# A change to a kernel

A Trainium2 kernel in raw Bass for eight cores. Each change is traced through the code before it is run; then its result is given, and at the end why.

## The inputs

From the reference program:

~~~python
kernel_name = 'mk_decoder_preln_d1_seqx_r4_006ba0'
~~~

The reference program's inputs, by name, type and shape, before any split over the cores:

~~~text
x: float32 [32, 128, 512]
ctx_512: float32 [32, 128, 128]
L0_attn_W_in: float32 [512, 1536]
L0_attn_b_in: float32 [1536]
L0_attn_W_out: float32 [512, 512]
L0_attn_b_out: float32 [512]
L0_attn_gamma: float32 [512]
L0_attn_beta: float32 [512]
L0_ffn_W_r: float32 [8, 512]
L0_ffn_b_r: float32 [8]
L0_ffn_W1: float32 [2048, 512]
L0_ffn_b1: float32 [2048]
L0_ffn_W2: float32 [512, 2048]
L0_ffn_b2: float32 [512]
L0_ffn_A1: float32 [8, 8, 512]
L0_ffn_B1: float32 [8, 2048, 8]
L0_ffn_A2: float32 [8, 8, 2048]
L0_ffn_B2: float32 [8, 512, 8]
~~~

## The kernel

This version passes the check below. Parts that the changes do not touch are left out, as marked.

~~~python
from contextlib import ExitStack
import numpy as np
import concourse.bass as bass
from concourse import mybir
F32 = mybir.dt.float32
F16 = mybir.dt.float16
ALU = mybir.AluOpType
ACT = mybir.ActivationFunctionType
AX = mybir.AxisListType
NCORES = 8
P = 128
BATCH, S, D = 32, 128, 512
ROWS = BATCH // NCORES
GB = 2
NG = ROWS // GB
T = GB * S
KC = D // P
F = 2048
FC = F // P
NH, KVH, DH = 32, 8, 16
HPG = NH // KVH
PAIRS = NH // 2
SLOT = 64
NE, R = 8, 8
ER = NE * R
U1W = ER + NE
ROT = D // 2
EPS = 1e-5
SCORE_SCALE = DH ** -0.5
IDENTITY_WEIGHT = 0.5
LORA_SCALE = 2.0
HUGE = 3.0e38
SX = 2.0 ** 6
SW = 2.0 ** 10
# ... lines 35 to 41 left out
N_COLS = sum(COLS.values())
class Signal:
    def __init__(self, sem, per_group, by=1):
        self.sem, self.per_group, self.by = sem, per_group, by
    def count(self, g, k=None):
        k = self.per_group if k is None else k
        return g * (self.per_group * self.by) + k * self.by
class Chain:
    def __init__(self, eng, sig):
        self.eng, self.sig, self.g, self.n = eng, sig, 0, 0
    def begin(self, g):
        self.g, self.n = g, 0
# ... lines 54 to 56 left out
    def link(self, instruction):
        self.step(instruction)
        self.eng.wait_ge(self.sig.sem, self.sig.count(self.g, self.n))
    def end(self):
        assert self.n == self.sig.per_group, (self.sig.sem, self.n)
def build(nc, x_d, keys_d, ctx_d, kconst_d, w_in_d, cols_d, b_kv_d, w_out_d, b_out_d,
          a1r_d, b_r_d, w1t_d, w2t_d, b2_d, b1t_d, a2t_d, b2t_d, rope_d, kd_d, out_d):
    ctx = ExitStack()
    with ctx:
        def sb(name, shape, dt=F32):
            return ctx.enter_context(nc.sbuf_tensor(name, shape, dt))
        def sem(name):
            return ctx.enter_context(nc.semaphore(name))
        def sig(name, per_group, by=1):
            return Signal(sem(name), per_group, by)
# ... lines 72 to 76 left out
        w1 = sb("w1", [P, 2, KC, F], F16)
        a1r = sb("a1r", [P, KC, 2, U1W], F16)
        a2 = sb("a2", [P, FC, 2, ER], F16)
        lb1h = sb("lb1h", [P, F], F16)
        lb1l = sb("lb1l", [P, F], F16)
        lb2h = sb("lb2h", [P, D], F16)
        lb2l = sb("lb2l", [P, D], F16)
        cols = sb("cols", [P, N_COLS])
        edges = np.cumsum([0, *COLS.values()])
        gamma, beta, bq, b1c = (cols[:, int(a):int(b)] for a, b in zip(edges[:-1], edges[1:]))
        bias_rows = sb("bias_rows", [P, 3 * D], F16)
# ... lines 88 to 95 left out
        small = sb("small", [P, 4, GB])
# ... lines 97 to 101 left out
        X = sb("X", [P, NG, GB, D])
        stat = sb("stat", [P, NG, GB, 6])
        mv = sb("mv", [P, NG, 3, GB, 2])
        nrm = sb("nrm", [P, NG, 11, GB])
        XN = sb("XN", [P, GB, D])
        OUT = sb("OUT", [P, GB, D])
        H1, H2 = (OUT[:, i, :].rearrange("p (s t) -> p s t", s=2) for i in range(2))
        xn1 = [XN, OUT]
# ... lines 110 to 116 left out
        KV = [KV0, part_b(2, 2).rearrange("p (b h n) -> p b h n", b=GB, h=2)]
        ffn_scratch = sb("ffn_scratch", [P, 1536])
        bias_stage = ffn_scratch
# ... lines 120 to 169 left out
        u2, us, z2f, z2g = (T2[:, i // 2, (i % 2) * GB * ER:(i % 2 + 1) * GB * ER].rearrange("p (b e) -> p b e", b=GB)
                            for i in range(4))
        z2s = sin[:, 0:GB * ER].bitcast(F16).rearrange("p (b h e) -> p b h e", b=GB, h=2)
# ... lines 173 to 178 left out
        stages += [(0, 0, KC * U1W), (0, KC * U1W, D), (0, KC * U1W + D, FC * ER)]
        stages += [(i, 0, 2048) for i in range(KC)]
        banks = [ctx.enter_context(nc.psum_tensor(f"bank{i}", [P, 512], F32)) for i in range(8)]
        FB, UB, AB = banks[0:2], banks[2], banks[3:8]
# ... lines 183 to 185 left out
        TURN_B = [[FB[0], FB[1]], [FB[0], FB[1]]]
        KV_B = [[[AB[3], AB[4]], [UB, AB[0]]], [[FB[0], FB[1]], [UB, AB[0]]]]
        Q_B = [[AB[1], AB[2]], [FB[0], FB[1]]]
        A_B = [AB[3], UB]
# ... lines 190 to 195 stand in the diff
        s_w_out = sem("w_out_loaded")
        s_rows = sem("row_constants_loaded")
        s_const = sem("constants_made")
        s_stage = [sem(f"stage{i}_loaded") for i in range(len(stages))]
# ... lines 200 to 207 left out
        x_in = [sem(f"x{g}_loaded") for g in range(NG)]
# ... lines 209 to 211 left out
        norm1 = sig("norm1_ready", 1)
# ... lines 213 to 215 left out
        xnT_ps = sig("xnT_in_psum", GB)
        xg_rdy = sig("xnT_with_gamma_and_beta", GB)
# ... lines 218 to 264 left out
        rho_rdy = sig("rho_ready", 2 * GB)
        zz_rdy = sig("z_parts_ready", 1)
        zT_ps = sig("zT_in_psum", 1)
        zT_rdy = sig("zT_ready", 1)
# ... lines 269 to 275 stand in the diff
        dve_x = sig("vector_step_x", 29 - GB)
        pool_n1 = sig("pool_step_norm1", NORM_STEPS)
        pool_l1 = sig("pool_step_l1", 2 * GB)
        pool_x = sig("pool_step_x", 2 * GB)
# ... lines 280 to 300 left out
        w1_v = w1t_d.rearrange("(k p) n -> p k n", p=P)
        w2_v = w2t_d.rearrange("(c p) n -> p c n", p=P)
        pieces = []
        for k in range(KC):
# ... lines 305 to 324 stand in the diff
            v = places[place][0:rows, first:first + int(np.prod(shape))]
            return v.rearrange("p (a n) -> p a n", a=shape[0]) if len(shape) == 2 else v
        def stage_count(i):
            return 16 * sum(len(pieces[j][0]) for j in range(i + 1) if slot_of[j] == slot_of[i])
        def split_before(i):
            place, first, n = stages[slot_of[i]]
            return max((j + 1 for j in range(i) for q, f, m in [stages[slot_of[j]]]
                        if q == place and f < first + n and first < f + m), default=0)
        def wait_split(eng, n):
            eng.wait_ge(s_lo, n)
        block = ctx.enter_context(nc.Block())
        @block.sync
        def _(sp):
            def load_piece(i):
                if i >= BEFORE_W2:
                    sp.wait_ge(x1_rdy.sem, x1_rdy.count(NG - 1))
                if split_before(i):
                    wait_split(sp, split_before(i))
                for (r0, r1), src in pieces[i][0]:
                    sp.dma_start(staged(i)[r0:r1], src).then_inc(s_stage[slot_of[i]], 16)
            def spread_keys(g):
                for a in range(2):
                    for i, part in enumerate((0, 0, 1)):
                        at = a * SLOT + i * DH
                        sp.dma_start(kx[at:at + DH, :, :, a, :],
                                     kd_d[part, g * GB:(g + 1) * GB].rearrange("b (g d) t -> d b g t", d=DH)).then_inc(kx_in.sem, 16)
            def store_max(g, b):
                sp.wait_ge(mT_rdy.sem, mT_rdy.count(g, b + 1))
                for a in range(2):
# ... lines 354 to 375 stand in the diff
            sp.dma_start(kd_d.rearrange("a b n t -> n a b t"), khl[:, :, :, :]).then_inc(s_kd, 16)
            sp.dma_start(vst[:, :, :], ctx_d[0:GB].rearrange("b t n -> t b n")).then_inc(v_in.sem, 16)
            sp.wait_ge(s_const, N_CONST)
            for a in range(2):
                at = a * SLOT + 3 * DH
# ... lines 381 to 391 stand in the diff
            spread_keys(1)
            for i in range(BEFORE_W2, n_pieces):
                load_piece(i)
            for b in range(GB):
                store_max(1, b)
            for g in range(NG):
                for b in range(GB):
                    sp.wait_ge(out_rdy.sem, out_rdy.count(g, b + 1))
                    sp.dma_start(out_d[g * GB + b], OUT[:, b, :]).then_inc(out_st.sem, 16)
# ... lines 401 to 406 stand in the diff
            pool.memset(idb[:, :], 0.0).then_inc(s_pconst, 1)
            pool.wait_ge(s_pconst, N_PCONST - 2)
            for m in (idf, idb):
# ... lines 410 to 412 left out
            n1, l1, xc = Chain(pool, pool_n1), Chain(pool, pool_l1), Chain(pool, pool_x)
            def rsqrt(chain, dst, src, scratch):
                n = src.shape[-1]
                chain.link(pool.tensor_tensor(scratch, src, small[:, 0, 0:n], ALU.add))
                return pool.tensor_tensor(dst, scratch, small[:, 1, 0:n], ALU.pow)
            def norm_scales(g):
                n1.begin(g)
# ... lines 420 to 429 stand in the diff
                pool.tensor_tensor(n[:, 6, :], n[:, 0, :], ones[:, 0:GB], ALU.add).then_inc(base1.sem, 1)
                n1.end()
            def token_weights(g, b):
                w = wn[:, g, b:b + 1]
                pool.wait_ge(norms.sem, norms.count(g, 2 * (b + 1)))
                l1.link(pool.tensor_tensor(w, ss[:, g, b, 0:1], ss[:, g, b, 1:2], ALU.mult))
                l1.link(pool.tensor_tensor(w, w, small[:, 1, 0:1], ALU.pow))
                pool.tensor_tensor(w, w, small[:, 3, 0:1], ALU.mult).then_inc(wn_rdy.sem, 1)
            def query_norm(g, b):
                pool.wait_ge(stats2.sem, stats2.count(g, b + 1))
                rsqrt(xc, nrm[:, g, 8, b:b + 1], mv[:, g, 1, b, 1:2], nrm[:, g, 7, b:b + 1]).then_inc(norm2.sem, 1)
# ... lines 441 to 447 left out
            def ffn_norm(g, b):
                pool.wait_ge(stats3.sem, stats3.count(g, b + 1))
                rsqrt(xc, nrm[:, g, 9, b:b + 1], mv[:, g, 2, b, 1:2], nrm[:, g, 10, b:b + 1]).then_inc(norm3.sem, 1)
# ... lines 451 to 456 left out
            pool.wait_ge(s_const, N_CONST)
# ... lines 458 to 469 left out
            l1.end()
# ... lines 471 to 475 left out
            xc.end()
            xc.begin(1)
# ... lines 478 to 486 left out
            xc.end()
            for c in range(FC):
                low_weighted(1, c)
        @block.scalar
# ... lines 491 to 498 stand in the diff
            def scale_xn(g, b):
                act.wait_ge(xnT_ps.sem, xnT_ps.count(g, b + 1))
                for k in range(KC):
                    cs = slice(k * P, (k + 1) * P)
                    last = act.activation(xn1[g][:, b, cs], TURN_B[g][b][:, cs], ACT.Identity, scale=gamma[:, k:k + 1], bias=beta[:, k:k + 1])
                last.then_inc(xg_rdy.sem, 1)
            def make_base(g):
                act.wait_ge(base1.sem, base1.count(g))
                act.wait_ge(pool_n1.sem, pool_n1.count(g))
                for b in range(GB):
                    act.wait_ge(xn_rdy.sem, xn_rdy.count(g, b + 1))
                    act.activation(X[:, g, b, :], X[:, g, b, :], ACT.Identity, scale=nrm[:, g, 6, b:b + 1], bias=nrm[:, g, 5, b:b + 1]).then_inc(base_rdy.sem, 1)
            def high_xn(g, b):
                act.wait_ge(xg_rdy.sem, xg_rdy.count(g, b + 1))
                act.activation(xnT[g][:, 0, :, b * S:(b + 1) * S], xn1[g][:, b, :].rearrange("p (k t) -> p k t", k=KC), ACT.Copy, scale=SX).then_inc(xn_hi.sem, 1)
            def kv_norms(g, b):
                act.wait_ge(kv_ps.sem, kv_ps.count(g, b + 1))
                act.activation(KV[g][:, b, 1, ROT:], KV_B[g][b][0][:, ROT:], ACT.Copy).then_inc(k_kept.sem, 1)
                for o in range(2):
                    if o:
                        act.wait_ge(v_turned.sem, v_turned.count(g, b + 1))
                    act.activation(junk[g], KV_B[g][b][o][:, :], ACT.Square, scale=1.0 / (SX * SW), accum_out=ss[:, g, b, o:o + 1]).then_inc(norms.sem, 1)
                    act.wait_ge(norms.sem, norms.count(g, 2 * b + o + 1))
            def scale_q(g, b):
                act.wait_ge(a_rdy.sem, a_rdy.count(g, b + 1))
                act.wait_ge(q_ps.sem, q_ps.count(g, 2 if g else b + 1))
                for c in range(KC):
                    src = Q_B[g][c // 2][:, (c % 2) * T + b * S:(c % 2) * T + (b + 1) * S]
                    act.activation(QA[g][:, b, c, :], src, ACT.Identity,
                                   scale=acol[:, g, b, c:c + 1], bias=bqa[:, g, b, c:c + 1]).then_inc(qa_rdy.sem, 1)
            def high_keys():
                act.wait_ge(s_kc, 16)
                act.activation(khl[:, 0], keys[:, :, :], ACT.Copy, scale=SQ).then_inc(s_khi, 1)
# ... lines 532 to 536 left out
            def high_query(g, b):
                act.wait_ge(q2_rdy.sem, q2_rdy.count(g, b + 1))
                if g:
                    act.wait_ge(qxT_ps.sem, qxT_ps.count(0))
                    act.wait_ge(h3T_ps.sem, h3T_ps.count(0))
                act.activation(Qx[b].rearrange("p h (s e) -> p h s e", e=DH)[:, :, 0:3:2, :],
                               Q2[:, b, :].rearrange("p (h e) -> p h e", h=NH).unsqueeze(2).to_broadcast([P, NH, 2, DH]), ACT.Copy, scale=SQ).then_inc(qx_hi.sem, 1)
            def second_queries(g, b):
                act.wait_ge(qxT_ps.sem, qxT_ps.count(g, 2 * b + 2))
                src = AB[2][:, :].bitcast(F16).rearrange("p (q t) -> p q t", t=P)
                act.activation(QxT[g][b][:, PAIRS // 2:, :], src, ACT.Copy).then_inc(qxT_b.sem, 1)
            def exps(g, b, u):
# ... lines 549 to 553 left out
                act.activation(ex[n % RING], AB[1 + u % 2][:, :], ACT.Exp, scale=SCORE_SCALE / (SQ * SQ), bias=lnsa[:, :]).then_inc(ex_rdy.sem, 1)
            def high_exp(g, b, u):
# ... lines 556 to 559 left out
                act.activation(exh[n % RING], ex[n % RING], ACT.Copy).then_inc(ex_hi_a.sem, 1)
            def high_h3(g, b):
                act.wait_ge(h3T_ps.sem, h3T_ps.count(g, b + 1))
                act.activation(h3T[:, 0, :, b * S:(b + 1) * S], AB[b][:, :].rearrange("p (k t) -> p k t", k=KC), ACT.Copy, scale=SX).then_inc(h3_hi.sem, 1)
# ... lines 564 to 568 left out
            def gelu(g, c, out, product, done, read):
# ... lines 570 to 572 left out
                act.activation(out[:, c % 2, :], HB[g][c][:, 0:T], ACT.Gelu_apprx_tanh, bias=b1c[:, c:c + 1], scale=1.0 / (SX * SW)).then_inc(done.sem, 1)
            def high_hidden(g, c):
                act.wait_ge(t2_rdy.sem, t2_rdy.count(g, c + 1))
                if c >= 2:
                    act.wait_ge(u2_used.sem, u2_used.count(g, c - 1))
                act.activation(t2s[:, c % 2, 0, :], T2[:, c % 2, :], ACT.Copy).then_inc(t2_hi.sem, 1)
                act.wait_ge(hs_rdy.sem, hs_rdy.count(g, c + 1))
# ... lines 580 to 632 stand in the diff
            for c in range(FC + 2):
                if c < FC:
                    gelu(0, c, H1, f1_ps, h1_rdy, hs_rdy)
                if c < GB:
                    high_query(1, c)
# ... lines 638 to 641 left out
                if c in (3, 5):
                    second_queries(1, c // 2 - 1)
                if c in (2, 4):
                    high_values(1, c // 2 - 1)
                if c in W2_HIGH:
                    high_weights(BEFORE_W2 + W2_HIGH.index(c))
# ... lines 648 to 664 left out
        def _(dve):
            dve.memset(ones[:, :], 1.0).then_inc(s_const, 1)
            dve.memset(unit16[:, :], SU).then_inc(s_const, 1)
            dve.memset(vx[:, :, :, DH:DH + 1], SQ).then_inc(s_const, 1)
            dve.memset(lnsa[:, :], float(np.log(SA))).then_inc(s_const, 1)
            dve.memset(bias_rows[:, :], 0.0).then_inc(s_const, 1)
            dve.memset(kx[:, :, :, :, :], 0.0).then_inc(s_const, 1)
            dve.memset(Qx[0], 0.0).then_inc(s_const, 1)
            for e in range(NE):
                dve.memset(descend[:, e:e + 1], float(NE - e)).then_inc(s_const, 1)
            dve.wait_ge(s_cols, 16)
            dve.wait_ge(s_const, N_CONST)
            l1, xc, ff, turned = Chain(dve, dve_l1), Chain(dve, dve_x), Chain(dve, dve_ff), Chain(dve, dve_rot)
            def low_weights(i, part=0, parts=1):
                loads, shape, hi, lo, scale = pieces[i]
                rows, n = lo.shape[0], shape[0] // parts
                cs = slice(part * n, (part + 1) * n)
                dve.wait_ge(s_hi, i + 1)
                low = dve.scalar_tensor_tensor(lo[:, cs], staged(i, rows)[:, cs], scale, hi[0:rows, cs], ALU.mult, ALU.subtract)
                if part == parts - 1:
                    low.then_inc(s_lo, 1)
            def low_keys():
                dve.wait_ge(s_khi, 1)
                dve.scalar_tensor_tensor(khl[:, 1], keys[:, :, :], SQ, khl[:, 0], ALU.mult, ALU.subtract).then_inc(s_klo, 1)
# ... lines 689 to 695 stand in the diff
                    stats(st1, g, 0, b, stats1)
            def norm_x(g):
# ... lines 698 to 709 stand in the diff
                dve.wait_ge(kv_ps.sem, kv_ps.count(g, b + 1))
                by_cos, by_sin = rot[b][:, 0], rot[b][:, 1]
                def turn_half(h):
                    half = KV_B[g][b][h]
                    turned.step(dve.tensor_tensor(by_cos[:, h], half[:, 0:ROT], cos, ALU.mult))
                    for o in range(2):
                        turned.step(dve.tensor_tensor(by_sin[:, h, o::2], half[:, 1 - o:ROT:2], sin[:, o::2], ALU.mult))
                turn_half(1)
                dve.wait_ge(turned.sig.sem, turned.sig.count(g, turned.n))
                dve.memset(fence[:, 0:1], 0.0).then_inc(v_turned.sem, 1)
                dve.wait_ge(norms.sem, norms.count(g, 2 * b + 1))
                turn_half(0)
                dve.wait_ge(turned.sig.sem, turned.sig.count(g, turned.n))
                turned.step(dve.tensor_tensor(by_cos, by_cos, by_sin, ALU.add))
                dve.wait_ge(norms.sem, norms.count(g, 2 * b + 2))
                dve.tensor_tensor(KV[g][:, b, 0, ROT:], KV_B[g][b][1][:, ROT:], KV[g][:, b, 1, ROT:], ALU.mult).then_inc(kv_used.sem, 1)
                dve.wait_ge(turned.sig.sem, turned.sig.count(g, turned.n))
                dve.wait_ge(kv_used.sem, kv_used.count(g, b + 1))
                dve.tensor_tensor(KV[g][:, b, 0, 0:ROT], by_cos[:, 0, :], by_cos[:, 1, :], ALU.mult).then_inc(pr_rdy.sem, 1)
            def make_a(g, b):
                dve.wait_ge(a_ps.sem, a_ps.count(g, b + 1))
                sums = A_B[g][:, b * KC:(b + 1) * KC]
                l1.link(dve.tensor_scalar(acol[:, g, b, :], sums, IDENTITY_WEIGHT, None, ALU.add))
                dve.scalar_tensor_tensor(bqa[:, g, b, :], acol[:, g, b, :], SX * SW, bq, ALU.mult, ALU.mult).then_inc(a_rdy.sem, 1)
            def make_x1(g, b):
                dve.wait_ge(y_ps.sem, y_ps.count(g, b + 1))
                dve.wait_ge(base_rdy.sem, base_rdy.count(g, b + 1))
                dve.scalar_tensor_tensor(X[:, g, b, :], Y_B[g][b][:, :], 1.0 / (SX * SW), X[:, g, b, :], ALU.mult, ALU.add).then_inc(x1_rdy.sem, 1)
            def stats_x1(g, b):
                dve.wait_ge(x1_rdy.sem, x1_rdy.count(g, b + 1))
                stats(st2, g, 1, b, stats2)
            def make_query(g, b):
                dve.wait_ge(norm2.sem, norm2.count(g, b + 1))
                dve.tensor_scalar(Q2[:, b, :], X[:, g, b, :], mv[:, g, 1, b, 0:1], nrm[:, g, 8, b:b + 1], ALU.subtract, ALU.mult).then_inc(q2_rdy.sem, 1)
# ... lines 744 to 747 left out
            def low_query(g, b):
                if g:
                    dve.wait_ge(qxT_ps.sem, qxT_ps.count(0))
                    dve.wait_ge(h3T_ps.sem, h3T_ps.count(0))
                if b:
                    xc.link(dve.memset(Qx[b][:, :, 3 * DH:SLOT], 0.0))
                dve.wait_ge(qx_hi.sem, qx_hi.count(g, b + 1))
                dve.scalar_tensor_tensor(Qx[b][:, :, DH:2 * DH], Q2[:, b, :].rearrange("p (h e) -> p h e", h=NH), SQ, Qx[b][:, :, 0:DH], ALU.mult, ALU.subtract).then_inc(qx_lo.sem, 1)
            def first_queries(g, b):
                dve.wait_ge(qxT_ps.sem, qxT_ps.count(g, 2 * b + 1))
                src = AB[1][:, :].bitcast(F16).rearrange("p (q t) -> p q t", t=P)
                dve.tensor_copy(QxT[g][b][:, 0:PAIRS // 2, :], src).then_inc(qxT_a.sem, 1)
# ... lines 760 to 842 left out
            def weigh_hidden(g, c):
# ... lines 844 to 853 left out
                dve.scalar_tensor_tensor(HS[:, s, :], H1[:, s, :], SH, T2[:, s, :], ALU.mult, ALU.add).then_inc(hs_rdy.sem, 1)
# ... lines 855 to 857 left out
            def adapter_out(g):
# ... lines 859 to 861 left out
                ff.link(dve.tensor_reduce(T2[:, 0, :].rearrange("p (b e) -> p b e", e=ER).unsqueeze(3),
                                          UBv.rearrange("p b h e -> p b e h"), AX.X, ALU.add))
# ... lines 864 to 866 left out
                ff.link(masked(z2f[:, :, :], us[:, :, :], 2))
                ff.link(masked(z2g[:, :, :], u2[:, :, :], 5))
                ff.link(dve.tensor_tensor(z2f[:, :, :], z2f[:, :, :], z2g[:, :, :], ALU.add))
                ff.link(dve.tensor_scalar(z2s[:, :, 0, :], z2f[:, :, :], 1.0 / SW, None, ALU.mult))
                dve.scalar_tensor_tensor(z2s[:, :, 1, :], z2f[:, :, :], 1.0 / SW, z2s[:, :, 0, :], ALU.mult, ALU.subtract).then_inc(z2_rdy.sem, 1)
# ... lines 872 to 874 left out
            def add_b2(g, b):
                dve.scalar_tensor_tensor(X[:, g, b, :], b2b[:, :], both[:, b:b + 1], X[:, g, b, :], ALU.mult, ALU.add).then_inc(b2_added.sem, 1)
            def output(g, b, bank):
                dve.wait_ge(yf_ps.sem, yf_ps.count(g, b + 1))
                dve.wait_ge(b2_added.sem, b2_added.count(g, b + 1))
                dve.scalar_tensor_tensor(OUT[:, b, :], bank[:, :], w1st[:, b:b + 1], X[:, g, b, :], ALU.mult, ALU.add).then_inc(out_rdy.sem, 1)
            def end_row(g, b, h):
# ... lines 882 to 963 stand in the diff
                if n == 13:
                    make_h3(0, 0)
                if n == 15:
# ... lines 967 to 971 left out
            make_x1(1, 0)
# ... lines 973 to 975 left out
            make_x1(1, 1)
            st2.end()
            st2.begin(1)
            for b in range(GB):
                stats_x1(1, b)
            st2.end()
# ... lines 982 to 984 left out
            xc.end()
# ... lines 986 to 1057 left out
        def _(pe):
# ... lines 1059 to 1065 left out
            def turn(src, b, bank, src_count, done):
                pe.wait_ge(*src_count)
                for k in range(KC):
                    last = pe.transpose(bank[:, k * P:(k + 1) * P], src[:, b, k * P:(k + 1) * P], idf[:, :])
# ... lines 1070 to 1084 left out
            def project_kv(g, b, half):
                if half == 0:
                    pe.wait_ge(xn_lo.sem, xn_lo.count(g, b + 1))
                    if (g, b) == (1, 0):
                        pe.wait_ge(xg_rdy.sem, xg_rdy.count(1))
# ... lines 1090 to 1092 left out
                bs = slice(b * S, (b + 1) * S)
# ... lines 1094 to 1101 left out
                if half == 1:
                    pe.wait_ge(s_bias_lo, 1)
                    for h in range(2):
                        last = mm(out[h][:, :], unit16[:, :], bias_rows[:, h * D:(h + 1) * D], start=False, stop=True, skip_group_check=True)
                    last.then_inc(kv_ps.sem, 1)
            def project_q(g, c, ts):
                for k in range(KC):
                    for xp, wp in PASSES:
                        last = mm(Q_B[g][c // 2][:, (c % 2) * T + ts.start:(c % 2) * T + ts.stop], w_in[:, wp, k, c * P:(c + 1) * P], xnT[g][:, xp, k, ts],
# ... lines 1111 to 1117 stand in the diff
                    last = project_q(0, c, slice(b * S, (b + 1) * S))
                last.then_inc(q_ps.sem, 1)
            def group_q(c):
                if c == 0:
                    kv_free(1, 0)
                last = project_q(1, c, slice(0, T))
                if c % 2 == 1:
                    last.then_inc(q_ps.sem, 1)
            def sum_tokens(g, b):
                if b:
                    pe.wait_ge(a_rdy.sem, a_rdy.count(g, b))
                else:
                    kv_free(g, 1 if g else 0)
                pe.wait_ge(pr_rdy.sem, pr_rdy.count(g, b + 1))
                pe.wait_ge(wn_rdy.sem, wn_rdy.count(g, b + 1))
                for c in range(KC):
                    col = b * KC + c
                    last = mm(A_B[g][:, col:col + 1], KV[g][:, b, 0, c * P:(c + 1) * P], wn[:, g, b:b + 1], start=True, stop=True)
                last.then_inc(a_ps.sem, 1)
            def project_y(g, b, chunks):
                if chunks[0] == 0:
                    pe.wait_ge(qa_rdy.sem, qa_rdy.count(g, KC * (b + 1)))
                    if g == 0:
                        pe.wait_ge(s_w_out, 16)
                        if b:
                            pe.wait_ge(a_rdy.sem, a_rdy.count(0))
                    else:
                        pe.wait_ge(qa_rdy.sem, qa_rdy.count(1))
                for c in chunks:
                    mm(Y_B[g][b][:, :], QA[g][:, b, c, :], w_out[:, c, :], start=(c == 0), stop=False, skip_group_check=True)
                if chunks[-1] == KC - 1:
                    mm(Y_B[g][b][:, :], unit16[:, :], bias_rows[:, 2 * D:], start=False, stop=True, skip_group_check=True).then_inc(y_ps.sem, 1)
            def turn_queries(g, b):
                pe.wait_ge(qx_lo.sem, qx_lo.count(g, b + 1))
                pe.wait_ge(qx_hi.sem, qx_hi.count(g, b + 1))
                if b:
                    pe.wait_ge(qxT_a.sem, qxT_a.count(g, b))
                    pe.wait_ge(qxT_b.sem, qxT_b.count(g, b))
                elif g == 0:
                    pe.wait_ge(qa_rdy.sem, qa_rdy.count(0))
                else:
                    pe.wait_ge(rhoB_rdy.sem, rhoB_rdy.count(0))
                for q in range(PAIRS):
                    dst = AB[1 + q // 8][:, :].bitcast(F16)[:, (q % 8) * P:(q % 8 + 1) * P]
                    last = pe.transpose(dst, Qx[b][:, 2 * q:2 * q + 2, :].rearrange("p h e -> p (h e)"), idb[:, :])
                    if q % 8 == 7:
                        last.then_inc(qxT_ps.sem, 1)
# ... lines 1165 to 1169 left out
            def scores_for_max(g, b, u):
# ... lines 1171 to 1184 left out
                for q in range(2):
                    last = mm(bank[:, q * 2 * P:(q + 1) * 2 * P], QxT[g][b][:, 2 * u + q, :],
                              kx[:, b, u, :, :].rearrange("p h t -> p (h t)"), start=True, stop=True)
                last.then_inc(sc_ps.sem, 1)
            def shifted_scores(g, b, u):
# ... lines 1190 to 1196 left out
                for a in range(2):
                    last = mm(AB[1 + u % 2][:, a * 2 * P:(a + 1) * 2 * P], kx[:, b, u, a, :],
                              QxT[g][b][:, 2 * u:2 * u + 2, :].rearrange("p q t -> p (q t)"), start=True, stop=True)
                last.then_inc(st_ps.sem, 1)
            def weigh_values(g, b, u):
# ... lines 1202 to 1211 left out
                for a in range(2):
                    for q in range(2):
                        at = (HPG * (u % 4) + 2 * q + a) * (DH + 1)
                        out = AB[3 + u // 4][:, at:at + DH + 1]
                        cs = slice((a * 2 + q) * P, (a * 2 + q + 1) * P)
# ... lines 1217 to 1219 left out
                        last = mm(out, lo, vx[:, b, u, 0:DH + 1], start=False, stop=True, skip_group_check=True)
                last.then_inc(pv_done.sem, 1)
            def adapter_and_router(g, b):
# ... lines 1223 to 1225 left out
                for k in range(KC):
                    mm(AB[0][:, at:at + 2 * U1W], h3T[:, 0, k, bs], a1r[:, k, :, :].rearrange("p h w -> p (h w)"),
                       start=(k == 0), stop=False, skip_group_check=True)
                    last = mm(AB[0][:, at:at + U1W], h3T[:, 1, k, bs], a1r[:, k, 0, :], start=False, stop=(k == KC - 1), skip_group_check=True)
                last.then_inc(u1_ps.sem, 1)
            def turn_routing(g):
                pe.wait_ge(zz_rdy.sem, zz_rdy.count(g))
                for k in range(2):
                    for b in range(GB):
                        dst = AB[0][:, 0:T].bitcast(F16)[:, (k * GB + b) * S:(k * GB + b + 1) * S]
                        last = pe.transpose(dst, zz[:, b, k].rearrange("p h e -> p (h e)"), idb[:, :])
                last.then_inc(zT_ps.sem, 1)
                pe.wait_ge(drho_rdy.sem, drho_rdy.count(g))
                for b in range(GB):
                    last = mm(AB[1][:, b * S:(b + 1) * S], ones[:, :], drho[:, b, :], start=True, stop=True)
                last.then_inc(rho_ps.sem, 1)
            def hidden(g, c):
# ... lines 1243 to 1251 left out
                cs = slice(c * P, (c + 1) * P)
# ... lines 1253 to 1256 left out
            def adapter_in(g, c, k):
                cs = slice(c * P, (c + 1) * P)
# ... lines 1259 to 1271 left out
            def second_down(g, c):
                pe.wait_ge(t2_lo.sem, t2_lo.count(g, c + 1))
                pe.wait_ge(t2_hi.sem, t2_hi.count(g, c + 1))
                for b in range(GB):
                    bs = slice(b * S, (b + 1) * S)
                    last = down(c, b * 2 * ER, t2s[:, c % 2, 0, bs], t2s[:, c % 2, 1, bs], c == 0 and b == 0)
                last.then_inc(u2_used.sem, 1)
            def sum_down(g, c):
                pe.wait_ge(hs_lo.sem, hs_lo.count(g, c + 1))
                pe.wait_ge(hs_hi.sem, hs_hi.count(g, c + 1))
                for b in range(GB):
                    bs = slice(b * S, (b + 1) * S)
                    last = down(c, (2 + b) * 2 * ER, hs[:, 0, c, bs], hs[:, 1, c, bs], False)
# ... lines 1285 to 1304 left out
            def turn_z2(g):
                pe.wait_ge(z2_rdy.sem, z2_rdy.count(g))
                for b in range(GB):
                    dst = UB[:, 0:GB * S // 2].bitcast(F16)[:, b * S:(b + 1) * S]
                    last = pe.transpose(dst, z2s[:, b].rearrange("p h e -> p (h e)"), idb[:, :])
                last.then_inc(z2T_ps.sem, 1)
# ... lines 1311 to 1315 left out
            pe.wait_ge(s_const, N_CONST)
# ... lines 1317 to 1320 left out
            project_kv(0, 0, 0)
            project_kv(0, 0, 1)
            row_q(0)
            turn_xn(1, 0)
            turn_xn(1, 1)
            project_kv(0, 1, 0)
            sum_tokens(0, 0)
# ... lines 1328 to 1366 stand in the diff
            turn_h3(0, 1)
            adapter_and_router(0, 1)
            for c in range(AHEAD):
                hidden(0, c)
# ... lines 1371 to 1380 left out
            for c in range(FC + 2):
                at = divmod(2 * (c - 4), KVH)
                if AHEAD + 3 <= c < FC:
                    hidden(0, c)
                if 4 <= c < 12:
                    scores_for_max(1, *at)
# ... lines 1387 to 1455 left out
                sum_down(1, c)
            for c in range(FC - 2, FC):
                width_out_last(1, c)
# ... lines 1459 to 1465 stand in the diff
N_ROWS = 2
W2_HIGH = (2, 4, 6, 8)
W2_LOW = (3, 4, 6, 12, 13, 14, 15, 16)
W2_BESIDE = (2, (0, 1, 1, 1, 1, 1, 1, 1, 1, 1, 1, 1, 1, 1, 1, 1, 0, 0, 0, 0), 6, 4)
PER_CORE = ("x", "keys", "ctx")
def kernel(**inputs):
# ... lines 1472 to 1481 left out
    feeds = [
# ... lines 1483 to 1486 left out
        ("cols", np.concatenate([columns(a["L0_attn_gamma"]), columns(a["L0_attn_beta"]), columns(a["L0_attn_b_in"][:D]),
# ... lines 1488 to 1501 left out
    for name, v in feeds:
# ... lines 1503 to 1506 left out
        args.append(nc.dram_tensor(f"in_{name}", one.shape, mybir.dt.from_np(one.dtype), kind="ExternalInput").ap())
    args.append(nc.dram_tensor("keys_split", (2, ROWS, P, S), F16, kind="Internal").ap())
    args.append(nc.dram_tensor("out_x", (ROWS, S, D), F32, kind="ExternalOutput").ap())
# ... lines 1510 to 1512 left out
~~~

## The check

Each version is built for the chip and then run in the instruction-level simulator with its race detector on. The run must end, and the outputs must be finite and agree with the reference within bounds. A version can fail by a data race, a semaphore race, a deadlock, NaN or inf, wrong values, a read of memory that it has not written, or a refusal by the build. The simulator fills memory that was never written with NaN and refuses most reads of bytes that still belong to an earlier tile.

## Change 1, to the kernel above

~~~diff
--- before.py
+++ after.py
@@ -190,6 +190,7 @@
         Y_B = [[AB[4], AB[3]], [FB[0], FB[1]]]
         s_cols = sem("columns_loaded")
         s_rope = sem("rope_loaded")
+        s_stage_zero = sem("bias_stage_cleared")
         s_bias = sem("bias_rows_loaded")
         s_bias_hi = sem("bias_high_made")
         s_bias_lo = sem("bias_low_made")
@@ -269,7 +270,7 @@
         drho_rdy = sig("rho_diagonal_ready", GB)
         rho_ps = sig("rho_rows_in_psum", 1)
         rhoB_rdy = sig("rho_rows_ready", 1)
-        dve_s1 = sig("vector_step_stats1", GB)
+        dve_s1 = sig("vector_step_stats1", 2 * GB)
         dve_l1 = sig("vector_step_l1", GB)
         dve_rot = sig("vector_step_rotation", 7 * GB)
         dve_s2 = sig("vector_step_stats2", GB)
@@ -305,20 +306,20 @@
             pieces.append(([((0, P), w_in_v[:, k, D:])], (2 * D,), w_in[:, 0, k, D:], w_in[:, 1, k, D:], SW))
         for k in range(KC):
             pieces.append(([((0, P), w_in_v[:, k, 0:D])], (D,), w_in[:, 0, k, 0:D], w_in[:, 1, k, 0:D], SW))
+        for k in range(KC):
+            pieces.append(([((0, P), w1_v[:, k, :])], (F,), w1[:, 0, k, :], w1[:, 1, k, :], SW))
         pieces.append(([((0, P), a1r_d.rearrange("(k p) n -> p k n", p=P))], (KC, U1W), a1r[:, :, 0, :], a1r[:, :, 1, :], SW))
+        pieces.append(([((0, ER), b1t_d), ((ER, P), b1t_d)], (F,), lb1h[:, :], lb1l[:, :], LORA_SCALE * SW))
         pieces.append(([((0, ER), b2t_d), ((ER, P), b2t_d)], (D,), lb2h[:, :], lb2l[:, :], LORA_SCALE * SW))
         pieces.append(([((0, P), a2t_d.rearrange("(c p) n -> p c n", p=P))], (FC, ER), a2[:, :, 0, :], a2[:, :, 1, :], SW))
-        pieces.append(([((0, ER), b1t_d), ((ER, P), b1t_d)], (F,), lb1h[:, :], lb1l[:, :], LORA_SCALE * SW))
-        for k in range(KC):
-            pieces.append(([((0, P), w1_v[:, k, :])], (F,), w1[:, 0, k, :], w1[:, 1, k, :], SW))
         for k in range(KC):
             pieces.append(([((0, P), w2_v[:, 4 * k:4 * k + 4, :])], (4, D), w2[:, 0, 4 * k:4 * k + 4, :], w2[:, 1, 4 * k:4 * k + 4, :], SW))
         n_pieces = len(pieces)
-        A1R = 2 * KC
-        B1T = A1R + 3
-        W1 = A1R + 4
+        W1 = 2 * KC
+        A1R = W1 + KC
+        B1T = A1R + 1
         BEFORE_W2 = n_pieces - KC
-        slot_of = [0, 1, 2, 3, 5, 6, 7, 8, 9, 10, 11, 4, 13, 12, 13, 12, 14, 15, 4, 14]
+        slot_of = [0, 1, 2, 3, 5, 6, 7, 8, 13, 12, 4, 13, 9, 4, 10, 11, 14, 15, 4, 14]
         def staged(i, rows=P):
             shape = pieces[i][1]
             place, first, _ = stages[slot_of[i]]
@@ -354,22 +355,24 @@
                     for i in range(2):
                         at = a * SLOT + 3 * DH + i
                         sp.dma_start(QxT[g][b][at:at + 1, :, :], mT[a * PAIRS:(a + 1) * PAIRS, b, i, :]).then_inc(mT_in[b].sem, 16)
+            sp.dma_start(X[:, 0, :, :], x_d[0:GB].rearrange("b s d -> s b d")).then_inc(x_in[0], 16)
+            sp.dma_start(cols[:, :], cols_d).then_inc(s_cols, 16)
+            load_piece(0)
+            sp.wait_ge(s_stage_zero, 1)
             for at in (0, 32):
                 sp.dma_start(bias_stage[at:at + 1, 0:2 * D], b_kv_d.unsqueeze(0)).then_inc(s_bias, 16)
                 sp.dma_start(bias_stage[at:at + 1, 2 * D:], b_out_d.unsqueeze(0)).then_inc(s_bias, 16)
-            sp.dma_start(cols[:, :], cols_d).then_inc(s_cols, 16)
-            sp.dma_start(X[:, 0, :, :], x_d[0:GB].rearrange("b s d -> s b d")).then_inc(x_in[0], 16)
-            for i in range(KC):
+            for i in range(1, KC):
                 load_piece(i)
             sp.dma_start(X[:, 1, :, :], x_d[GB:2 * GB].rearrange("b s d -> s b d")).then_inc(x_in[1], 16)
             sp.dma_start(rope[:, :, :], rope_d).then_inc(s_rope, 16)
-            for i in range(KC, A1R):
+            for i in range(KC, W1):
                 load_piece(i)
             sp.dma_start(w_out[:, :, :], w_out_d.rearrange("(k p) n -> p k n", p=P)).then_inc(s_w_out, 16)
             sp.dma_start(keys[:, :, :], keys_d.rearrange("b n t -> n b t")).then_inc(s_kc, 16)
             sp.dma_start(b2b[:, :], b2_d.partition_broadcast(P)).then_inc(s_rows, 16)
             sp.dma_start(brb[:, :], b_r_d.partition_broadcast(P)).then_inc(s_rows, 16)
-            for i in range(A1R, W1 + 1):
+            for i in range(W1, W1 + 3):
                 load_piece(i)
             sp.wait_ge(s_khi, 1)
             sp.wait_ge(s_klo, 1)
@@ -381,11 +384,13 @@
                 sp.dma_start(kx[at:at + DH, :, :, a, :], kconst_d).then_inc(s_kconst, 16)
             sp.wait_ge(s_kd, 16)
             spread_keys(0)
-            load_piece(W1 + 1)
+            load_piece(W1 + 3)
+            load_piece(A1R)
+            for i in (A1R + 2, A1R + 3):
+                load_piece(i)
             store_max(0, 0)
-            load_piece(W1 + 2)
+            load_piece(B1T)
             store_max(0, 1)
-            load_piece(W1 + 3)
             sp.wait_ge(v_lo.sem, v_lo.count(0))
             sp.dma_start(vst[:, :, :], ctx_d[GB:2 * GB].rearrange("b t n -> t b n")).then_inc(v_in.sem, 16)
             sp.wait_ge(st_ps.sem, st_ps.count(0))
@@ -401,6 +406,7 @@
             sp.wait_ge(out_st.sem, out_st.count(NG - 1))
         @block.gpsimd
         def _(pool):
+            pool.memset(bias_stage[0:64, :], 0.0).then_inc(s_stage_zero, 1)
             for i, v in enumerate((EPS, -0.5, -1.0, (1.0 - IDENTITY_WEIGHT) / (SX * SW) ** 2)):
                 pool.memset(small[:, i, :], v).then_inc(s_pconst, 1)
             pool.memset(idf[:, :], 0.0).then_inc(s_pconst, 1)
@@ -420,10 +426,8 @@
                 pool.wait_ge(stats1.sem, stats1.count(g))
                 mean, var = mv[:, g, 0, :, 0], mv[:, g, 0, :, 1]
                 n = nrm[:, g]
+                pool.tensor_tensor(n[:, 4, :], n[:, 3, :], small[:, 1, :], ALU.pow).then_inc(norm1.sem, 1)
                 n1.link(pool.tensor_tensor(n[:, 7, :], var, small[:, 0, :], ALU.add))
-                n1.link(pool.tensor_tensor(n[:, 2, :], n[:, 7, :], small[:, 0, :], ALU.mult))
-                n1.link(pool.tensor_tensor(n[:, 3, :], n[:, 2, :], var, ALU.add))
-                pool.tensor_tensor(n[:, 4, :], n[:, 3, :], small[:, 1, :], ALU.pow).then_inc(norm1.sem, 1)
                 n1.link(pool.tensor_tensor(n[:, 0, :], n[:, 7, :], small[:, 1, :], ALU.pow))
                 n1.link(pool.tensor_tensor(n[:, 1, :], n[:, 0, :], mean, ALU.mult))
                 n1.step(pool.tensor_tensor(n[:, 5, :], n[:, 1, :], small[:, 2, :], ALU.mult))
@@ -491,8 +495,7 @@
         def _(act):
             act.wait_ge(s_bias, 16 * 4)
             act.wait_ge(s_const, N_CONST)
-            for at in (0, 32):
-                act.activation(bias_rows[at:at + 1, :], bias_stage[at:at + 1, :], ACT.Copy, scale=SX).then_inc(s_bias_hi, 1)
+            act.activation(bias_rows[0:64, :], bias_stage[0:64, :], ACT.Copy, scale=SX).then_inc(s_bias_hi, 1)
             def high_weights(i):
                 act.wait_ge(s_stage[slot_of[i]], stage_count(i))
                 act.activation(pieces[i][2], staged(i), ACT.Copy, scale=pieces[i][4]).then_inc(s_hi, 1)
@@ -580,53 +583,45 @@
                 act.activation(hs[:, 0, c, :], HS[:, c % 2, :], ACT.Copy).then_inc(hs_hi.sem, 1)
             high_weights(0)
             high_weights(1)
-            act.wait_ge(s_cols, 16)
-            scale_xn(0, 0)
             high_xn(0, 0)
-            for i in range(2, KC):
+            high_weights(2)
+            high_xn(0, 1)
+            for i in range(3, W1):
                 high_weights(i)
-            scale_xn(0, 1)
-            high_xn(0, 1)
-            for i in range(KC, A1R):
-                high_weights(i)
+            kv_norms(0, 0)
+            wait_split(act, W1)
             scale_xn(1, 0)
-            kv_norms(0, 0)
-            wait_split(act, A1R)
             high_xn(1, 0)
+            make_base(0)
+            scale_q(0, 0)
+            kv_norms(0, 1)
             scale_xn(1, 1)
             high_xn(1, 1)
-            scale_q(0, 0)
-            kv_norms(0, 1)
-            make_base(0)
             high_keys()
-            for i in range(A1R, A1R + 2):
-                high_weights(i)
+            high_weights(W1)
+            high_query(0, 0)
             scale_q(0, 1)
-            high_weights(A1R + 2)
-            act.wait_ge(s_const, N_CONST)
-            high_query(0, 0)
+            second_queries(0, 0)
+            high_weights(W1 + 1)
+            high_query(0, 1)
+            high_weights(W1 + 2)
+            second_queries(0, 1)
             kv_norms(1, 0)
-            make_base(1)
-            second_queries(0, 0)
-            high_query(0, 1)
-            high_weights(B1T)
-            high_weights(W1)
-            kv_norms(1, 1)
-            second_queries(0, 1)
             high_values(0, 0)
             high_values(0, 1)
-            high_weights(W1 + 1)
-            high_weights(W1 + 2)
+            high_weights(W1 + 3)
             for n in range(GB * KVH):
                 exps(0, *divmod(n, KVH))
                 if n % 2:
                     high_exp(0, *divmod(n - 1, KVH))
                 if n == 0:
-                    scale_q(1, 0)
-                if n == 5:
-                    high_weights(W1 + 3)
-                if n == 3:
-                    scale_q(1, 1)
+                    kv_norms(1, 1)
+                if n in (1, 4, 6, 8):
+                    high_weights(A1R + (1, 4, 6, 8).index(n))
+                if n in (11, 13):
+                    scale_q(1, n // 2 - 5)
+                if n == 9:
+                    make_base(1)
             high_h3(0, 0)
             high_h3(0, 1)
             router_exps(0)
@@ -689,7 +684,12 @@
             def stats(chain, g, norm, b, sig_):
                 chain.link(dve.bn_stats(stat[:, g, b, :], X[:, g, b, :]))
                 dve.memset(fence[:, 0:1], 0.0)
-                dve.bn_aggr(mv[:, g, norm, b, :], stat[:, g, b, :]).then_inc(sig_.sem, 1)
+                aggr = dve.bn_aggr(mv[:, g, norm, b, :], stat[:, g, b, :])
+                if norm:
+                    aggr.then_inc(sig_.sem, 1)
+                else:
+                    chain.link(aggr)
+                    dve.tensor_scalar(nrm[:, g, 3, b:b + 1], mv[:, g, 0, b, 1:2], 1.0 + EPS, EPS * EPS, ALU.mult, ALU.add).then_inc(sig_.sem, 1)
             def stats_x(g):
                 dve.wait_ge(x_in[g], 16)
                 for b in range(GB):
@@ -698,12 +698,18 @@
                 dve.wait_ge(norm1.sem, norm1.count(g))
                 for b in range(GB):
                     dve.tensor_scalar(xn1[g][:, b, :], X[:, g, b, :], mv[:, g, 0, b, 0:1], nrm[:, g, 4, b:b + 1], ALU.subtract, ALU.mult).then_inc(xn_rdy.sem, 1)
+            def scale_first_xn(b):
+                dve.wait_ge(xnT_ps.sem, xnT_ps.count(0, b + 1))
+                for k in range(KC):
+                    cs = slice(k * P, (k + 1) * P)
+                    last = dve.tensor_scalar(xn1[0][:, b, cs], TURN_B[0][b][:, cs], gamma[:, k:k + 1], beta[:, k:k + 1], ALU.mult, ALU.add)
+                last.then_inc(xg_rdy.sem, 1)
             def low_xn(g, b):
                 dve.wait_ge(xn_hi.sem, xn_hi.count(g, b + 1))
                 bs = slice(b * S, (b + 1) * S)
                 dve.scalar_tensor_tensor(xnT[g][:, 1, :, bs], xn1[g][:, b, :].rearrange("p (k t) -> p k t", k=KC), SX, xnT[g][:, 0, :, bs], ALU.mult, ALU.subtract).then_inc(xn_lo.sem, 1)
             def low_bias():
-                dve.wait_ge(s_bias_hi, 2)
+                dve.wait_ge(s_bias_hi, 1)
                 dve.scalar_tensor_tensor(bias_rows[32:33, :], bias_stage[32:33, :], SX, bias_rows[32:33, :], ALU.mult, ALU.subtract).then_inc(s_bias_lo, 1)
             def multiply_kv(g, b):
                 dve.wait_ge(s_rope, 16)
@@ -882,82 +888,83 @@
                 divide_values(g, b, h)
                 add_attention(g, b, h)
             st1, st2 = Chain(dve, dve_s1), Chain(dve, dve_s2)
-            low_bias()
             st1.begin(0)
             st2.begin(0)
             stats_x(0)
             st1.end()
+            norm_x(0)
             low_weights(0)
-            norm_x(0)
+            scale_first_xn(0)
             low_weights(1)
+            low_xn(0, 0)
+            scale_first_xn(1)
+            low_weights(2)
+            low_xn(0, 1)
+            low_weights(3)
+            low_bias()
             st1.begin(1)
             stats_x(1)
             st1.end()
-            low_xn(0, 0)
-            for i in range(2, KC):
-                low_weights(i)
-            low_xn(0, 1)
             norm_x(1)
-            for i in range(KC, A1R):
+            for i in range(KC, W1):
                 low_weights(i)
             l1.begin(0)
             turned.begin(0)
             multiply_kv(0, 0)
             low_xn(1, 0)
             make_a(0, 0)
-            low_xn(1, 1)
             multiply_kv(0, 1)
             turned.end()
+            low_xn(1, 1)
             low_keys()
-            for i in range(A1R, A1R + 2):
-                low_weights(i)
+            low_weights(W1)
+            xc.begin(0)
+            make_x1(0, 0)
+            stats_x1(0, 0)
+            make_query(0, 0)
+            low_query(0, 0)
             make_a(0, 1)
             l1.end()
             l1.begin(1)
             turned.begin(1)
-            xc.begin(0)
-            make_x1(0, 0)
-            stats_x1(0, 0)
-            low_weights(A1R + 2)
-            make_query(0, 0)
+            first_queries(0, 0)
+            low_weights(W1 + 1)
             make_x1(0, 1)
             stats_x1(0, 1)
-            low_query(0, 0)
-            multiply_kv(1, 0)
-            make_query(0, 1)
-            first_queries(0, 0)
-            low_query(0, 1)
             for u in range(KVH):
                 take_max(0, 0, u)
                 if u == 1:
-                    low_weights(B1T)
+                    make_query(0, 1)
+                if u == 3:
+                    low_query(0, 1)
                 if u == 4:
+                    low_weights(W1 + 2)
+                if u == 6:
                     first_queries(0, 1)
-            multiply_kv(1, 1)
-            turned.end()
+            multiply_kv(1, 0)
             for u in range(KVH):
                 take_max(0, 1, u)
                 if u == 1:
                     split_max(0, 0)
                 if u in (2, 3):
                     low_values(0, u - 2)
-                if u == 4:
-                    make_a(1, 0)
-                    low_weights(W1)
-                if u == 6:
-                    make_a(1, 1)
-            l1.end()
             split_max(0, 1)
-            low_weights(W1 + 1)
+            low_weights(W1 + 3)
             for n in range(GB * KVH):
                 if n % 2:
                     split_exp(0, *divmod(n, KVH))
                 if n == 7:
                     end_row(0, 0, 0)
-                if n == 2:
-                    low_weights(W1 + 2)
-                if n == 10:
-                    low_weights(W1 + 3)
+                if n == 0:
+                    multiply_kv(1, 1)
+                    turned.end()
+                if n in (2, 4, 6, 8):
+                    low_weights(A1R + n // 2 - 1)
+                if n == 5:
+                    make_a(1, 0)
+                if n == 9:
+                    make_a(1, 1)
+                    l1.end()
                 if n == 11:
                     end_row(0, 0, 1)
                     stats_x2(0, 0)
@@ -1111,7 +1118,7 @@
                                   start=(k == 0 and (xp, wp) == PASSES[0]), stop=(k == KC - 1 and (xp, wp) == PASSES[-1]), skip_group_check=True)
                 return last
             def row_q(b):
-                wait_split(pe, A1R)
+                wait_split(pe, W1)
                 if b:
                     pe.wait_ge(qa_rdy.sem, qa_rdy.count(0, KC))
                 for c in range(KC):
@@ -1328,39 +1335,35 @@
             project_kv(0, 1, 1)
             project_y(0, 0, range(KC))
             row_q(1)
+            sum_tokens(0, 1)
+            turn_queries(0, 0)
             project_kv(1, 0, 0)
-            sum_tokens(0, 1)
-            project_kv(1, 0, 1)
             project_y(0, 1, range(KC))
-            turn_queries(0, 0)
-            project_kv(1, 1, 0)
             for u in range(KVH):
                 scores_for_max(0, 0, u)
                 if u == 1:
-                    project_kv(1, 1, 1)
-                if u == 3:
+                    project_kv(1, 0, 1)
+                if u == 4:
                     turn_queries(0, 1)
-                if u in (4, 6):
-                    group_q(u // 2 - 2)
-            sum_tokens(1, 0)
             for u in range(KVH):
                 scores_for_max(0, 1, u)
                 if u == 1:
                     turn_max(0, 0)
-                if u in (1, 3):
-                    group_q(2 + u // 2)
-                if u == 5:
-                    sum_tokens(1, 1)
+                if u in (2, 5):
+                    project_kv(1, 1, u // 3)
             turn_max(0, 1)
             for n in range(GB * KVH + LAG):
                 if n < GB * KVH:
                     shifted_scores(0, *divmod(n, KVH))
                 if n >= LAG:
                     weigh_values(0, *divmod(n - LAG, KVH))
-                if 12 <= n < 12 + KC:
-                    project_y(1, 0, [n - 12])
+                if n in (2, 4, 6, 8):
+                    group_q(n // 2 - 1)
+                if n in (5, 9):
+                    sum_tokens(1, n // 8)
                 if n == 17:
                     turn_h3(0, 0)
+            project_y(1, 0, range(KC))
             project_y(1, 1, range(KC))
             wait_split(pe, A1R + 1)
             adapter_and_router(0, 0)
@@ -1459,7 +1462,7 @@
             turn_z2(1)
             for b in range(GB):
                 adapter_up(1, b, YL[b])
-NORM_STEPS = 6
+NORM_STEPS = 4
 WARM_UP = (90, 36, 16, 24)
 N_PCONST = 8
 N_CONST = 7 + NE
~~~

### Trace

1. Inventory, in diff order.
 - Sync: new `s_stage_zero`. `dve_s1` goes to `2 * GB` = 4.
 - Pieces: new order is w_in 0–7, w1 8–11, a1r 12, b1 13, b2 14, a2 15, w2 16–19. Constants are W1=8, A1R=12, B1T=13, with a new `slot_of`.
 - SP: x and cols load first. The bias DMAs follow `s_stage_zero`. Pieces 8, 9, 10, then 11, 12, 14, 15, then 13.
 - Pool: clears `bias_stage[0:64]`. `norm_scales` loses two links.
 - ACT: one 64-row bias copy. The first two `scale_xn` calls leave, and the rest is reordered.
 - DVE: `stats` computes `nrm` row 3, `scale_first_xn` is new, and the rest is reordered.
 - PE: the group 1 projections move later (FB, UB, AB0). `NORM_STEPS = 4`.

2. Norm arithmetic. The old steps gave n7=var+EPS, n2=n7·EPS, n3=n2+var, which is var(1+EPS)+EPS². The new `tensor_scalar(... 1.0 + EPS, EPS * EPS, ALU.mult, ALU.add)` gives the same value into row 3. It reads `mv` right after `chain.link(aggr)`, which waits for completion, so the stale same-engine read that the Trainium skill's VectorE page warns of does not arise. Two links for each of two rows make 4, matching `2 * GB`. In the `norm` = 1 case there is one link per row, so `dve_s2` stays GB.

3. Is row 3 ready for Pool? `stats1` is now incremented by the instruction that writes row 3, and Pool waits `stats1.count(g)` before the `pow`. Mean and variance completed before that instruction was issued. The remaining n1 steps are n7, n0, n1, n5: four, equal to `NORM_STEPS`. Row 6 still carries `base1`.

4. Bias. Who writes partitions 1–31 and 33–63 of `bias_stage` before ACT reads 0:64? The Pool memset does. SP waits `s_stage_zero` before the four row DMAs, and ACT waits `s_bias` 64, so memset, DMA and copy are ordered. `bias_rows` was cleared under `s_const`, which ACT also waits. Rows 0 and 32 get the high part and the others 0·SX = 0. `low_bias` waits `s_bias_hi` ≥ 1, which is now the sole increment, and rewrites row 32. PE waits `s_bias_lo`. The sum is unchanged.

5. `scale_first_xn(b)`. It waits `xnT_ps.count(0, b+1)`, so the transposes have finished reading XN and writing FB[b]. It has one PSUM tensor and two fp32 pointer scalars from SBUF, all starting at partition 0, which is legal. DVE waited `s_cols` at its start. ACT lost its own `s_cols` wait, but its first gamma read, `scale_xn(1, 0)`, follows `high_xn(0, 0)`, which waits an `xg_rdy` raised by DVE after `s_cols`. Four scalings per row, the last raising `xg_rdy`, match the old count.

6. Can PE overwrite FB[1] in `turn_xn(1, 1)` while DVE reads it? The group 1 source comes from `norm_x(1)`, which DVE issues after `low_xn(0, 1)`. That in turn waits `xn_hi`, raised after `xg_rdy(0, 2)`. `turn` waits its source count, so the read is over.

7. Staging. Slot 13 takes pieces 8 and 11: `split_before(11)` ≥ 9, with stage counts 16 and 32. Slot 12 holds piece 9, place 0, 0..2048. Pieces 12, 14 and 15 in slots 9, 10, 11 overlap it and wait `s_lo` ≥ 10. Their ranges are 0..288, 288..800 and 800..1824, which are disjoint. Slot 4: piece 10 gives 16, and piece 13 waits `s_lo` ≥ 11 and its two DMAs reach 48. ACT converts 0..11, then 12, 13, 14, 15 at n = 1, 4, 6, 8. DVE does 12..15 at n = 2, 4, 6, 8, so the `i + 1` thresholds are met in index order. What else lives under slot 4's place is left out.

8. Does SP deadlock? `load_piece(12)` needs piece 9's low half, which DVE makes after `first_queries(0, 0)`. That needs the first query turn, not any maximum. `load_piece(13)` needs piece 10's low half at `take_max` u = 4. ACT reaches `high_weights(W1 + 2)` after `high_query(0, 1)`, fed by `make_query(0, 1)` at u = 1. The keys are spread before all of this. The loads close.

9. Early cross-engine order. PE `row_q(1)` waits `qa_rdy` 4, and `sum_tokens(0, 1)` feeds `make_a(0, 1)`. ACT `scale_q(0, 1)` then raises `qa_rdy` to 8, releasing `turn_queries(0, 0)`. DVE reaches `make_a(0, 1)` after `low_query(0, 0)`, whose `qx_hi` comes from `high_query(0, 0)`, placed before `scale_q(0, 1)` on ACT. `project_y(0, 1)` into AB3 waits `a_rdy.count(0)`, after the sums there are read.

10. The `turn_queries(0, 1)` call after scores u = 4 needs `qx_lo(0, 1)`, made after `take_max` u = 3. DVE's evacuation at u = 6 follows. No visible cycle.

11. Late group 1 order. `project_kv(1, 1, u // 3)` at u = 2, 5 gives halves 0 and 1. `multiply_kv(1, 1)` and `kv_norms(1, 1)` run at n = 0. PE at n = 5 does `sum_tokens(1, 0)` (5 // 8 = 0) after that bank is freed, and DVE does `make_a(1, 0)` at n = 5. At n = 9 PE needs that `a_rdy`. `split_exp(0, ...5)` needs scores already issued. `group_q` gets 0..3 at n = 2, 4, 6, 8, and ACT scales rows 0, 1 at n = 11, 13. `project_y(1, 0)` waits `qa_rdy.count(1)`, so FB is read out first.

12. Weights at use. PE waits `wait_split(pe, A1R + 1)` = 13 before the router, covering w1 (12) and a1r. The later pieces 13–15 are split by DVE at n ≤ 8, before `make_h3(0, 0)` at n = 13 on the same engine, and `h3T` for the FFN depends on that. Moved waits such as `wait_split(act, W1)` keep all eight w_in pieces covered.

13. What stays unseen: the bank of `turn_max`, Pool's order of `query_norm(0, 1)` against `token_weights(1, 0)`, and whether `rot[1]`, `junk[1]`, `KV[1]` or `xnT[1]` share bytes with the `ex` rings, now that they live into the exponent loop. No printed line makes any of these a fault.

14. Weighing. Every traced count, slot and wait agrees. The riskiest visible new access is the 64-partition read of `bias_stage`, closed by `sp.wait_ge(s_stage_zero, 1)` ahead of the DMAs that `s_bias` counts. The remaining risk is a race or a cycle in the hidden aliasing and Pool order. The forecast is that the version passes.

Verdict before the run: it passes the check (chance of passing: 66 in 100).

### Result

The version passed the check. It also gave the right result on a Trainium2 chip.

## Why change 1 passed

A near version deadlocked:

~~~text
DeadlockException: Deadlock detected!
simulate(): machine quiescent with 22 timeline(s) still parked — deadlock:
  core 0 I-102: parked on SemWait { wait: SyncWait { sync_type: semaphore, id: 172, ant_name: Some("max_rows_split"), wait_mode: sem_ge_imm, wait_value: Some(1), wait_reg: None }, receive_overhead_ns: 0 }
  core 0 I-1208: parked on SemWait { wait: SyncWait { sync_type: semaphore, id: 162, ant_name: Some("qx_high"), wait_mode: sem_ge_imm, wait_value: Some(2), wait_reg: None }, receive_overhead_ns: 7 }
[cut]
~~~

From that version to this one:

~~~diff
--- before.py
+++ after.py
@@ -604,8 +604,8 @@
             second_queries(0, 0)
             high_weights(W1 + 1)
-            kv_norms(1, 0)
             high_query(0, 1)
             high_weights(W1 + 2)
             second_queries(0, 1)
+            kv_norms(1, 0)
             high_values(0, 0)
             high_values(0, 1)
@@ -956,5 +956,5 @@
                 if n == 7:
                     end_row(0, 0, 0)
-                if n == 1:
+                if n == 0:
                     multiply_kv(1, 1)
                     turned.end()
~~~

The riskiest point is the order of cross-engine work around `kv_norms(1, 0)`. On ACT it waits `v_turned.count(1, 1)`, which DVE raises inside `multiply_kv(1, 0)`, placed after the whole first `take_max` loop. That loop calls `low_query(0, 1)` at `u == 3`, which waits `qx_hi.count(0, 2)`, raised by ACT in `high_query(0, 1)`. The passing order puts `high_query(0, 1)` ahead of `kv_norms(1, 0)`, so DVE leaves the loop and turns the values.

In the near version `kv_norms(1, 0)` came first. ACT then waited for DVE and DVE for ACT. The message shows I-1208 parked on `qx_high` with value 2, exactly `low_query(0, 1)`. I-102 on `max_rows_split` is likely downstream, since `split_max` comes later on DVE.

The second moved line probably guards a like cycle. ACT's `kv_norms(1, 1)` at `n == 0` needs `multiply_kv(1, 1)`. At `n == 1` that would follow `split_exp` of item 1, which likely needs an exponential ACT issues only after `kv_norms(1, 1)`. The body of `split_exp` is left out and this cycle was not run apart. The deciding rule comes from the code: each engine's stream stops at its `wait_ge`, and the increment it needs must not sit behind a wait for work placed after that `wait_ge` on the stopped engine.

The trace in hindsight. The forecast was right. Steps 8 and 10 came nearest: step 8 fed `high_query(0, 1)` from `make_query(0, 1)`, and step 10 followed `qx_lo(0, 1)` to the second query turn. But they never asked what ACT waits for in `kv_norms(1, 0)`, the `v_turned` that DVE raises only after its first `take_max` loop. Step 11 places `kv_norms(1, 1)` and `multiply_kv(1, 1)` at n = 0 without tracing that same wait against `split_exp`. So the real danger was closed only in part. Step 13's doubts about hidden aliasing and Pool order rested on left-out lines; the pass finds no fault there in the simulator, and the chip gave the right result.

To carry over. When work of two row groups is interleaved on several engines, follow each wait in the middle of a moved helper to the increment on the other engine, and check that nothing issued earlier there waits for work placed after the helper.
